# A change to a kernel

A Trainium2 kernel in raw Bass. Each change is traced through the code before it is run; then its result is given, and at the end why.

## The inputs

The reference program's inputs, by name, type and shape:

~~~text
L0_attn_hidden_states: float32 [2, 1024, 512]
L0_attn_Wq: float32 [4096, 512]
L0_attn_Wk: float32 [1024, 512]
L0_attn_Wv: float32 [1024, 512]
L0_attn_Wo: float32 [512, 4096]
L0_ffn_Wq: float32 [64, 512]
L0_ffn_Wr: float32 [48, 64]
L0_ffn_aux_keys: float32 [128, 64]
L0_ffn_aux_values: float32 [128, 512]
L0_ffn_Wvd: float32 [32, 512]
L0_ffn_Wvu: float32 [512, 32]
L0_ffn_Wu1: float32 [128, 512]
L0_ffn_bu1: float32 [128]
L0_ffn_Wu2: float32 [1, 128]
L0_ffn_bu2: float32 [1]
L0_ffn_gate_w1: float32 []
L0_ffn_gate_bias: float32 []
L0_ffn_log_rel: float32 [128]
L1_attn_Wq: float32 [512, 512]
L1_attn_Wk: float32 [512, 128]
L1_attn_Wv: float32 [512, 128]
L1_attn_Wo: float32 [512, 512]
L1_ffn_W: float32 [512, 512]
L1_ffn_bias: float32 [512]
L1_ffn_A: float32 [16, 16, 512]
L1_ffn_Bf: float32 [16, 512, 16]
L1_ffn_coeffs: float32 [16]
L1_ffn_scales: float32 [16]
~~~

## The kernel

This version passes the check below. Parts that the changes do not touch are left out, as marked.

~~~python
from contextlib import ExitStack
import numpy as np
import concourse.bass as bass
from concourse import mybir
F = mybir.dt.float32
R = mybir.dt.float32r
BF = mybir.dt.bfloat16
ALU = mybir.AluOpType
ACT = mybir.ActivationFunctionType
AX = mybir.AxisListType
P = 128
B, S, E = 2, 1024, 512
NT = S // P
EC = E // P
H0, KV0, D0 = 32, 8, 128
GQ = H0 // KV0
KV1, D1 = 8, 16
NSLOT, BOT, RDIM, VB, TOPK = 128, 64, 48, 32, 8
LN_EPS = 1e-5
# ... lines 20 to 23 left out
CQ = 2 * P
HALF = S // 2
# ... lines 26 to 35 left out
def build(nc, a, out):
    ctx = ExitStack()
    with ctx:
        def sbuf(stack, name, shape, dt=F):
            return stack.enter_context(nc.sbuf_tensor(name, shape, dt))
        def sem(name):
            return ctx.enter_context(nc.semaphore(name))
# ... lines 43 to 47 left out
        bu1_c = sbuf(ctx, "bu1_c", [P, 1])
        wu2_c = sbuf(ctx, "wu2_c", [P, 1])
        scal_b = sbuf(ctx, "scal_b", [P, 4])
# ... lines 51 to 53 left out
        router = sbuf(ctx, "router", [P, 2 * P])
        auxvu = sbuf(ctx, "auxvu", [P, E])
        mv0 = sbuf(ctx, "mv0", [P, B * NT, 2])
        rstd0 = sbuf(ctx, "rstd0", [P, B * NT])
        half_norm = sbuf(ctx, "half_norm", [P, B * NT])
        cs1 = sbuf(ctx, "cs1", [P, NT, 2 * D1])
        xts = ExitStack()
        with xts:
            xT_hi = sbuf(xts, "xT_hi", [P, EC, S], R)
            xT_lo = sbuf(xts, "xT_lo", [P, EC, S], R)
        xgs = ExitStack()
        with xgs:
            x_s = sbuf(xgs, "x_s", [P, NT - 1, E])
            g_s = sbuf(xgs, "g_s", [P, NT - 1, E])
        p1 = sbuf(ctx, "p1", [P, 3, GQ, 512])
        sumT = sbuf(ctx, "sumT", [P, 2, S])
        acc = sbuf(ctx, "acc", [P, NT, E])
# ... lines 71 to 73 left out
        psum = ctx.enter_context(nc.psum_tensor("psum", [P, 8, 512], F))
        g0_dram = nc.dram_tensor("g0_scratch", [B * S, E], F, kind="Internal").ap()
# ... lines 76 to 101 stand in the diff
            sinT = sbuf(phx, "sinT", [P, S])
            raw = sbuf(phx, "raw", [P, HALF])
            swp = sbuf(phx, "swp", [P, HALF])
            q_f = sbuf(phx, "q_f", [P, HALF])
            k_f = sbuf(phx, "k_f", [P, S])
            wq_hi = sbuf(phx, "wq_hi", [P, GQ, 512], R)
            wq_lo = sbuf(phx, "wq_lo", [P, GQ, 512], R)
# ... lines 109 to 114 stand in the diff
            qT_lo = sbuf(phx, "qT_lo", [P, GQ, S], R)
            pha = ExitStack()
            with pha:
# ... lines 118 to 120 left out
                queryT = sbuf(pha, "queryT", [P, S])
                zb = sbuf(pha, "zb", [P, S])
                zt = sbuf(pha, "zt", [P, S])
# ... lines 124 to 128 left out
                ex_a = sbuf(pha, "ex_a", [P, NT, E])
                above = sbuf(pha, "above", [P, 1520])
                xn = sbuf(pha, "xn", [P, NT, E])
            phb = ExitStack()
# ... lines 133 to 144 left out
        with phd:
            phc = ExitStack()
            with phc:
# ... lines 148 to 153 left out
                g_last = sbuf(phc, "g_last", [P, E])
            kT1 = sbuf(phd, "kT1", [P, 3, S], R)
            wo1 = sbuf(phd, "wo1", [P, EC, E])
            qTa = sbuf(phd, "qTa", [P, NP1, S], R)
            qTb = sbuf(phd, "qTb", [P, 2 * NP1, S], R)
            nm1 = sbuf(phd, "nm1", [P, 2, 2, 2, NT])
            nmn = sbuf(phd, "nmn", [P, 2, NT, 2])
            rc1 = sbuf(phd, "rc1", [P, 2 * GQ * S // P])
            junk = sbuf(phd, "junk", [P, 4, 512], BF)
            o_st = sbuf(phd, "o_st", [P, 2, 512])
            y_sb = sbuf(phd, "y_sb", [P, NY, E])
            gx = sbuf(phd, "gx", [P, NT, E])
            q1 = sbuf(phd, "q1", [P, NT, E])
            k1 = sbuf(phd, "k1", [P, NT, KV1 * D1])
            bias_b = sbuf(phd, "bias_b", [P, E])
# ... lines 169 to 171 left out
            ctxT = sbuf(phd, "ctxT", [P, EC, S])
            ra = sbuf(phd, "ra", [P, QK1])
            rb = sbuf(phd, "rb", [P, QK1])
# ... lines 175 to 181 stand in the diff
            "g0_ready", "g0_stored",
            "tabs_loaded", "w_loaded0", "w_loaded1", "w_hi_done", "w_ready", "prep_psum", "raw_ready", "swapped", "roped",
# ... lines 184 to 202 left out
        def hilo(pe, dst, lhs, rhs, start=True, stop=True):
# ... lines 204 to 265 left out
        def staged(n, kind):
            src = w_st[:, n % 2, :]
# ... lines 268 to 287 left out
        NKM, NQM = 3, 4
# ... lines 289 to 307 left out
        def ring_orders():
# ... lines 309 to 311 left out
            for g in range(NQ1):
                for c in range(CH):
                    gn, cn = ahead(g, c)
                    if gn < NQ1:
                        kr += [("S", gn, cn, j) for j in range(GQ)]
                    q = qm_turn(g, c)
                    if q:
                        qr += [("S", q[0], q[1], q[2] + j) for j in range(GQ)]
# ... lines 320 to 333 left out
        block = ctx.enter_context(nc.Block())
# ... lines 335 to 357 stand in the diff
                I0, L0 = NI * b, NL * b
# ... lines 359 to 371 left out
                for k in range(NY):
# ... lines 373 to 381 stand in the diff
                load_item(6)
                sp.wait_ge(s["g0_ready"], b + 1)
                g0b = g0_dram.rearrange("(b t p) e -> b p t e", b=B, p=P)[b, :, :, :]
                sp.dma_start(g0b, xn[:]).then_inc(s["g0_stored"], 16)
# ... lines 386 to 398 left out
                for h in range(2):
                    cs = slice(2 * h, 2 * h + 2)
# ... lines 401 to 406 left out
                sp.dma_start(bias_b[:], a["bias1"].partition_broadcast(P)[:, 0, :]).then_inc(s["bias_loaded"], 16)
# ... lines 408 to 413 left out
                for g in range(NQ1):
                    for half in range(2):
# ... lines 416 to 419 left out
                        cols = slice(512 * half, 512 * half + 512)
# ... lines 421 to 448 left out
            for k in range(NY):
                sp.wait_ge(s[f"y_stored{k}"], ONE + 4 * NT * B)
            sp.wait_ge(s["g0_stored"], 16 * B)
        @block.gpsimd
        def _(pool):
            give_credit(pool, "gpsimd")
            pool.memset(router[:], 0.0).then_inc(s["consts"], 1)
# ... lines 456 to 458 left out
            pool.memset(pr_ones[:], 1.0)
            pool.memset(ones[:], 1.0)
            pool.drain()
# ... lines 462 to 470 left out
            pool.affine_select(out=row64[:], in_=row64[:], compare_op=ALU.not_equal, fill=1.0, base=-BOT,
                               pattern=[[0, 1]], channel_multiplier=1)
# ... lines 473 to 480 stand in the diff
                    _, kind, _, j = ITEMS[n]
# ... lines 482 to 484 left out
                def rope(n):
                    _, kind, g, j, half = LUMPS[n]
                    cols = slice(HALF * half, HALF * half + HALF)
                    pool.wait_ge(s["raw_ready"], L0 + n + 1)
                    if kind == "k":
                        need(pool, "k_ready", 2 * (KV0 * b + g))
                        dst = k_f[:, cols]
                    else:
                        need(pool, "q_ready", Q0 + Q_ORDER[g, j, half])
                        dst = q_f[:]
                    pool.tensor_tensor(dst, raw[:], cosT[:, cols], ALU.mult).then_inc(s["cos_mul"], 1)
                    pool.wait_ge(s["swapped"], 32 * (L0 + n + 1))
                    pool.tensor_tensor(swp[:], swp[:], sinT[:, cols], ALU.mult).then_inc(s["rope_mul"], 1)
                    pool.wait_ge(s["rope_mul"], L0 + n + 1)
                    pool.tensor_tensor(dst, dst, swp[:], ALU.add).then_inc(s["roped"], 1)
                def q_rest(n):
                    _, _, g, j, half = LUMPS[n]
                    cols = slice(HALF * half, HALF * half + HALF)
# ... lines 503 to 510 stand in the diff
                        .then_inc(s["xn_ready"], 1)
                split_lo(0)
                pool.wait_ge(s["wa_hi_done"], b + 1)
# ... lines 514 to 519 stand in the diff
                rope(1)
                split_lo(4)
# ... lines 522 to 531 left out
                def residual(t):
                    pool.wait_ge(s["oproj_evac"], NU * (b + 1) - NT + t + 1)
                    pool.tensor_tensor(acc[:, t, :], acc[:, t, :], g_s[:, t, :], ALU.mult).then_inc(s["x1_mul"], 1)
                    pool.wait_ge(s["x1_mul"], (NT - 1) * b + t + 1)
                    pool.tensor_tensor(acc[:, t, :], acc[:, t, :], x_s[:, t, :], ALU.add).then_inc(s["x1_sum"], 1)
                def w1_split(n):
                    c, cols = n // 2, slice(W1_STEP * (n % 2), W1_STEP * (n % 2) + W1_STEP)
                    if n % 4 == 0:
                        pool.wait_ge(s[f"w1_loaded{n // 4}"], 32 * (b + 1))
                    pool.tensor_copy(w1_hi[:, c, cols], w1_f[:, c, cols]).then_inc(s["w1_hi_done"], 1)
# ... lines 542 to 544 left out
                def rstd1(lo, hi):
                    pool.wait_ge(s["x1_stats"], NT * b + hi)
                    pool.tensor_tensor(rs1[:, lo:hi], rs1[:, lo:hi], minus_half[:, 0:hi - lo], ALU.pow).then_inc(s["x1_rstd"], 1)
# ... lines 548 to 567 left out
                def k_stack(g, ts, done):
                    n = ts.stop - ts.start
                    src = k1[:].rearrange("p t (g d) -> p t g d", d=D1)[:, ts, g, :]
                    dst = k_st[:, g % 2, ts, :, :]
# ... lines 572 to 575 left out
                    pool.drain()
# ... lines 577 to 580 left out
                def q_parts(g, ts):
                    src = q1[:].rearrange("p t (g j d) -> p t g j d", j=GQ, d=D1)[:, ts, g, :, :]
                    return src, q_st[:, g % 2, ts, :, :]
                def q_stack_hi(g, ts):
                    src, dst = q_parts(g, ts)
# ... lines 586 to 588 left out
                def q_stack_lo(g, ts, done):
                    src, dst = q_parts(g, ts)
                    pool.drain()
# ... lines 592 to 594 left out
                def mask_diagonal(g, c):
                    pool.wait_ge(s["km_exp"], NKR * b + K_RING["S", g, c, GQ - 1] + 1)
# ... lines 597 to 600 left out
                def max_rows(g, p):
# ... lines 602 to 604 left out
                    pool.drain()
                    pool.tensor_scalar(nmn[:, p, :, :], m, -1.0, None, ALU.mult)
                    pool.drain()
                    pool.tensor_copy(heads[:, :, :, MX], nmn[:, p, :, :])
                    pool.drain()
                    pool.tensor_tensor(heads[:, :, :, MX + 1], nmn[:, p, :, :], heads[:, :, :, MX].bitcast(F), ALU.subtract)\
                        .then_inc(s["nm_ready"], 1)
                def normalize(n):
                    pool.wait_ge(s["recip_spread"], 16 * 2 * GQ * (NPR * b + n + 1))
                    for half in range(2):
                        cols = slice(512 * half, 512 * half + 512)
# ... lines 616 to 651 left out
        @block.tensor
        def _(pe):
# ... lines 654 to 677 stand in the diff
                    pe.wait_ge(s["xn_ready"], base + t + 1)
                    pe.wait_ge(s["xT_lo_done"], ONE + base + max(t - 1, 0))
                    for c in range(EC):
                        last = pe.matmul(bank(t % 2)[:, c * P:(c + 1) * P], src[:, t, c * P:(c + 1) * P], ident[:],
# ... lines 682 to 686 left out
                M, O, TA, TB = 7, 6, 4, 5
# ... lines 688 to 691 left out
                def lump(n):
# ... lines 693 to 696 left out
                    for c in range(EC):
                        last = hilo(pe, bank(M), (w[0][:, c * P:(c + 1) * P], w[1][:, c * P:(c + 1) * P]),
                                    xT(c, HALF * half, HALF * half + HALF), c == 0, c == EC - 1)
                    last.then_inc(s["prep_psum"], 1)
                    m_user[0] = (s["raw_ready"], L0 + n + 1)
                for t in range(NT):
# ... lines 703 to 708 stand in the diff
                    for c in range(EC):
                        last = hilo(pe, bank(4 + h), (wa_hi[:, c, P:2 * P], wa_lo[:, c, P:2 * P]),
# ... lines 711 to 714 left out
                pe.wait_ge(s["query_done"], 2 * (b + 1))
                for t in range(NT):
# ... lines 717 to 722 stand in the diff
                                    xT(c, 512 * h, 512 * h + 512), c == 0, c == EC - 1)
# ... lines 724 to 726 left out
                for t in range(NT):
                    last = pe.matmul(psum[:, 2 + t // 4, (t % 4) * P:(t % 4 + 1) * P], sc[:, t, :], ident[:],
# ... lines 729 to 734 stand in the diff
                lump(3)
                pe.wait_ge(s["eT_done"], b + 1)
                def aux(t):
                    if t >= 4:
                        pe.wait_ge(s["g0_lin"], ONE + NT * b + t - 3)
                    pe.matmul(bank(2 + t % 4), eT[:, t, :], auxvu[:], start=True, stop=True).then_inc(s["aux_psum"], 1)
# ... lines 741 to 746 left out
                def scores(t):
# ... lines 748 to 755 left out
                    for bi, part in enumerate((slots[0:4], slots[4:])):
# ... lines 757 to 760 left out
                        dst = psum[:, 2 * (t % 2) + bi, 0:n * P]
# ... lines 762 to 852 left out
                def stack_T(x):
# ... lines 854 to 868 left out
                    for i in range(4):
                        t = 4 * half + i
                        src = k_st[:, g % 2, t, :, :] if what == "K" else q_st[:, g % 2, t, 2 * p:2 * p + 2, :]
# ... lines 872 to 893 left out
                def pv1(g, c):
                    i, q0, w = k_chunks()[c]
                    half = q0 // 512
                    if c in DIAG:
                        pe.wait_ge(s["p_masked"], len(DIAG) * (NQ1 * b + g) + DIAG.index(c) + 1)
                    else:
                        pe.wait_ge(s["km_exp"], K0 + K_RING["S", g, c, GQ - 1] + 1)
                    if i == 0:
                        pe.wait_ge(s["pv1_evac"], ONE + P0 + 2 * g + half)
                    at = q0 - 512 * half
                    for j in range(GQ):
                        last = pe.matmul(psum[VS * j:VS * (j + 1), Y1, at:at + w], v_st[:, i, g, :], p1[:, c % 3, j, 0:w],
                                         start=(i == 0), stop=(i == 4 * half + 3))
                    if i == 4 * half + 3:
                        last.then_inc(s["pv1_psum"], 1)
# ... lines 909 to 946 left out
                for g in range(NQ1):
                    for c in range(CH):
# ... lines 949 to 957 left out
                        for j in range(GQ):
                            if nxt[0] < NQ1:
# ... lines 960 to 968 stand in the diff
                    for t in range(YT, NT):
                        y_part(t, c)
        @block.scalar
        def _(act):
# ... lines 973 to 984 stand in the diff
                def hi_of(t, base):
                    act.wait_ge(s["xT_psum"], base + t + 1)
                    act.activation(xT_hi[:, :, t * P:(t + 1) * P], psum[:, t % 2, :].rearrange("p (c n) -> p c n", c=EC),
                                   ACT.Copy).then_inc(s["xT_hi_done"], 1)
                I0, L0, Q0, N0, C0, U0 = NI * b, NL * b, NQ * b, NS * b, NC * b, NU * b
                M, O, TA, TB = 7, 6, 4, 5
                def w_hi(n):
# ... lines 992 to 1003 left out
                    act.activation(w_slot(kind, j)[0], staged(n, kind), ACT.Copy).then_inc(s["w_hi_done"], 1)
                def raw_copy(n):
# ... lines 1006 to 1008 left out
                    act.activation(raw[:], psum[:, M, :], ACT.Copy).then_inc(s["raw_ready"], 1)
                def q_hi(n):
# ... lines 1011 to 1013 left out
                    act.activation(qT_hi[:, j, HALF * half:HALF * half + HALF], q_f[:], ACT.Copy).then_inc(s["q_hi_done"], 1)
                def k_hi(g, copy):
                    act.wait_ge(s["roped"], L0 + LUMP_OF["k", g, 0, 1] + 1)
                    need(act, "scores_ready", N0 + TG * g)
# ... lines 1018 to 1025 stand in the diff
                    if t == 1:
                        act.wait_ge(s["y_ready"], ONE + NT * b)
                        w_hi(0)
                    if t == 3:
                        act.wait_ge(s["wa_loaded"], 16 * (b + 1))
                        act.activation(wa_hi[:], wa_f[:], ACT.Copy).then_inc(s["wa_hi_done"], 1)
                    if t in (5, 6):
                        w_hi(t - 4)
# ... lines 1034 to 1039 stand in the diff
                                          psum[:, bk, :].rearrange("p (t k n) -> p t k n", t=2, k=2)[:, :, 0, :], ACT.Copy)
                last.then_inc(s["sc_done"], 1)
                w_hi(4)
                for h in range(2):
                    cols = slice(512 * h, 512 * h + 512)
                    act.wait_ge(s["z_psum"], 2 * b + h + 1)
# ... lines 1046 to 1051 stand in the diff
                for t in range(NT):
                    last = act.activation(sc[:, t, :], rep[:, t, :], ACT.Exp, bias=sma[:, 6, t:t + 1])
# ... lines 1054 to 1057 left out
                act.activation(eT[:].rearrange("p t n -> p (t n)"),
                               psum[:, 2:4, :].rearrange("p a n -> p (a n)"), ACT.Copy).then_inc(s["eT_done"], 1)
# ... lines 1060 to 1064 left out
                for t in range(NT):
                    act.wait_ge(s["g0_lin"], ONE + NT * b + t + 1)
                    act.activation(ex_a[:, t, :], xn[:, t, :], ACT.Tanh, scale=0.5).then_inc(s["g0_exp"], 1)
# ... lines 1068 to 1074 left out
                def exp(t):
                    act.wait_ge(s["negmax_ready"], N0 + t + 1)
                    need(act, "t_full", 2 * (N0 + t - 2))
                    act.activation(probs[:, t % 3, :], psum[:, 2 * (t % 2):2 * (t % 2) + 2, :]
                                   .rearrange("p a n -> p (a n)")[:, 0:KEYS], ACT.Exp, bias=stat[:, 0, t % 4:t % 4 + 1],
                                   accum_out=stat[:, 1, t % 4:t % 4 + 1]).then_inc(s["exp_done"], 1)
# ... lines 1081 to 1091 left out
                def o_hi(c):
                    act.wait_ge(s["pv_done"], C0 + c + 1)
                    need(act, "oproj_psum", U0 + c // 2)
                    cols = slice(CQ * (c % 2), CQ * (c % 2) + CQ)
                    act.activation(oT_hi[:, cols], psum[:, O, cols], ACT.Copy).then_inc(s["o_hi_done"], 1)
# ... lines 1097 to 1143 left out
                def stack_evac(x):
                    what, g, p, half = x
                    cols = slice(512 * half, 512 * half + 512)
                    dst = {"K": kT1[:, g % 3, cols], "T1": qTa[:, p, cols], "T2": qTb[:, 2 * (g % 2) + p, cols]}[what]
                    n = K_RING[x]
                    act.wait_ge(s["km_psum"], K0 + n + 1)
                    act.activation(dst, psum[:, KM + n % NKM, :], ACT.Copy).then_inc(s["km_exp"], 1)
# ... lines 1151 to 1155 left out
                def out_evac(g, half):
                    act.wait_ge(s["pv1_psum"], P0 + 2 * g + half + 1)
                    act.wait_ge(s[f"o_moved{half}"], moved(b, g))
                    act.activation(o_st[:, half, :], psum[:, Y1, :], ACT.Copy).then_inc(s["pv1_evac"], 1)
# ... lines 1160 to 1177 left out
        def _(dve):
            give_credit(dve, "vector")
# ... lines 1180 to 1224 stand in the diff
                    dve.tensor_tensor(xT_lo[:, :, t * P:(t + 1) * P], psum[:, t % 2, :].rearrange("p (c n) -> p c n", c=EC),
                                      xT_hi[:, :, t * P:(t + 1) * P].bitcast(F), ALU.subtract).then_inc(s["xT_lo_done"], 1)
                I0, L0, Q0, N0, C0, U0 = NI * b, NL * b, NQ * b, NS * b, NC * b, NU * b
                M, O, TA, TB = 7, 6, 4, 5
                def k_lo(g, copy):
                    n = 2 * (KV0 * b + g) + copy
                    dve.wait_ge(s["k_hi_done"], n + 1)
# ... lines 1232 to 1257 stand in the diff
                dve.drain()
                for t in range(NT):
                    dve.match_replace(rep[:, t, :], top8[:, t, :], sc[:, t, :], -3.0e38)
                dve.drain()
                dve.tensor_tensor(rep[:], rep[:], sc[:], ALU.is_equal)
                dve.drain()
                for i, bk in enumerate((0, 1, 4, 5)):
                    dve.scalar_tensor_tensor(rep[:, 2 * i:2 * i + 2, :], rep[:, 2 * i:2 * i + 2, :], NEG,
                                             psum[:, bk, :].rearrange("p (t k n) -> p t k n", t=2, k=2)[:, :, 1, :],
                                             ALU.mult, ALU.add)
                dve.drain()
                dve.tensor_reduce(mx, rep[:], AX.X, ALU.max, negate=True).then_inc(s["att_in"], 1)
                dve.wait_ge(s["z_ready"], 2 * (b + 1))
                dve.tensor_scalar(zt[:], zt[:], GELU_A, 1.0, ALU.mult, ALU.add)
                dve.drain()
                dve.tensor_tensor(zt[:], zt[:], zb[:], ALU.mult).then_inc(s["gelu_in"], 1)
                dve.wait_ge(s["att_exp"], b + 1)
                dve.tensor_reduce(ssum, sc[:], AX.X, ALU.add)
                dve.wait_ge(s["gelu_exp"], b + 1)
                dve.scalar_tensor_tensor(zt[:], zt[:], 1.0, zb[:], ALU.add, ALU.mult).then_inc(s["gelu_out"], 1)
                k_lo(0, 0)
                dve.wait_ge(s["learned_psum"], b + 1)
                dve.tensor_scalar(sig, psum[:, O, 0:NT], 0.5, scal_b[:, 0:1], ALU.mult, ALU.add).then_inc(s["gate_in"], 1)
                dve.drain()
# ... lines 1282 to 1285 left out
                dve.drain()
                dve.tensor_tensor(u, u, hn, ALU.add)
                dve.drain()
                dve.tensor_scalar(u, u, 0.0, 5.0, ALU.max, ALU.min)
                dve.drain()
                dve.tensor_scalar(u, u, 0.5, 1.0 / 1.5, ALU.subtract, ALU.mult)
                dve.drain()
                dve.tensor_scalar(u, u, 0.0, 1.0, ALU.max, ALU.min)
                dve.drain()
                dve.tensor_scalar(u, u, scal_b[:, 1:2], scal_b[:, 2:3], ALU.mult, ALU.add).then_inc(s["gate_in"], 1)
                dve.wait_ge(s["gate_exp"], 2 * b + 2)
                dve.tensor_scalar(gate, u, 0.5, 0.5, ALU.mult, ALU.add)
                dve.drain()
                dve.tensor_scalar(tmp, gate, 0.05, None, ALU.is_ge)
                dve.drain()
                dve.tensor_tensor(gate, gate, tmp, ALU.mult)
                dve.drain()
                dve.tensor_tensor(coef, coef, gate, ALU.mult)
                dve.drain()
# ... lines 1305 to 1309 left out
                for t in range(NT):
                    dve.wait_ge(s["aux_psum"], NT * b + t + 1)
                    dve.scalar_tensor_tensor(xn[:, t, :], psum[:, 2 + t % 4, :], coef[:, t:t + 1], xn[:, t, :],
                                             ALU.mult, ALU.add).then_inc(s["g0_lin"], 1)
# ... lines 1314 to 1317 left out
                dve.drain()
                def negmax(t):
# ... lines 1320 to 1323 left out
                    dve.tensor_tensor(sl, sl, m, ALU.add).then_inc(s["masked"], 1)
# ... lines 1325 to 1328 left out
                def recip(t):
                    dve.wait_ge(s["exp_done"], N0 + t + 1)
                    dve.reciprocal(stat[:, 2, t % 4:t % 4 + 1], stat[:, 1, t % 4:t % 4 + 1]).then_inc(s["recip_ready"], 1)
                def t_lo(t):
                    for k in range(2):
                        n = 4 - k
                        dve.wait_ge(s["t_hi_done"], 2 * (N0 + t) + k + 1)
                        dst = (slice(None), (t // 2) % 2, slice(4 * k, 4 * k + n), slice((t % 2) * P, (t % 2 + 1) * P))
                        dve.tensor_tensor(pT_lo[dst], psum[:, TA + k, 0:n * P].rearrange("p (k n) -> p k n", k=n),
                                          pT_hi[dst].bitcast(F), ALU.subtract).then_inc(s["t_evac"], 1)
                def o_lo(c):
                    dve.wait_ge(s["o_hi_done"], C0 + c + 1)
                    cols = slice(CQ * (c % 2), CQ * (c % 2) + CQ)
                    dve.tensor_tensor(oT_lo[:, cols], psum[:, O, cols], oT_hi[:, cols].bitcast(F), ALU.subtract)\
                        .then_inc(s["o_lo_done"], 1)
                def v_lo_of(p):
                    for f in range(V_FILLS):
                        dve.wait_ge(s["v_hi_done"], V_FILLS * (KV0 // 2 * b + p) + f + 1)
                        sl = (slice(None), slice(2 * f, 2 * f + 2), slice(None))
                        dve.scalar_tensor_tensor(v_lo[sl], psum[:, M if f % 2 == 0 else O, :].rearrange("p (k n) -> p k n", k=2), 0.5,
                                          v_hi[sl].bitcast(F), ALU.mult, ALU.subtract).then_inc(s["v_evac"], 1)
# ... lines 1350 to 1356 left out
                def stats1(t):
                    dve.bn_stats(st1[:, t, :], acc[:, t, :])
                    dve.drain()
                    dve.bn_aggr(mv1[:, t, :], st1[:, t, :])
                    dve.drain()
                    dve.tensor_scalar(rs1[:, t:t + 1], mv1[:, t, 1:2], LN_EPS, None, ALU.add).then_inc(s["x1_stats"], 1)
                def xn1(t):
                    if t in (0, 4, 6, 7):
                        dve.wait_ge(s["x1_rstd"], 4 * b + (0, 4, 6, 7).index(t) + 1)
                    dve.tensor_scalar(gx[:, t, :], acc[:, t, :], mv1[:, t, 0:1], rs1[:, t:t + 1],
                                      ALU.subtract, ALU.mult).then_inc(s["xn_ready"], 1)
# ... lines 1368 to 1391 left out
                dve.drain()
# ... lines 1393 to 1397 left out
                dve.drain()
                dve.wait_ge(s["xx_loaded"], 32 * (b + 1))
                dve.tensor_tensor(end, end, x_last[:], ALU.add)
                dve.drain()
                stats1(NT - 1)
                def qkv_out(u):
# ... lines 1404 to 1415 left out
                    dve.drain()
                    dve.tensor_tensor(q1[:, u, :], ra[:, 0:E], rb[:, 0:E], ALU.add)
                    dve.tensor_tensor(k1[:, u, :], ra[:, E:QK1], rb[:, E:QK1], ALU.add).then_inc(s["qkv_evac"], 1)
# ... lines 1419 to 1421 left out
                    dve.tensor_tensor(g_lin[:, u % 2, :], psum[:, 6 + u % 2, :], bias_b[:], ALU.add).then_inc(s["ffn_lin"], 1)
                def silu(u):
                    dve.wait_ge(s["ffn_exp"], NT * b + u + 1)
                    dve.scalar_tensor_tensor(gx[:, u, :], g_exp[:, u % 2, :], 1.0, g_lin[:, u % 2, :],
                                             ALU.add, ALU.mult).then_inc(s["ffn_done"], 1)
# ... lines 1427 to 1435 left out
                dve.drain()
# ... lines 1437 to 1442 left out
                def maximum(g, p, e):
# ... lines 1444 to 1448 left out
                    src, dst = psum[:, QM + n % NQM, 0:w], nm1[:, p, h, k0 // 512, i:i + 1]
# ... lines 1450 to 1455 left out
                def max_rows(g, p):
                    dve.wait_ge(s["qm_max"], Q1 + Q_RING["S", g, p, 2 * CH - 1] + 1)
                    dve.tensor_tensor(nm1[:, p, :, 0, 4:NT], nm1[:, p, :, 0, 4:NT], nm1[:, p, :, 1, 4:NT], ALU.max)\
                        .then_inc(s["nm_max"], 1)
                def sum_recip(n):
                    dve.wait_ge(s["sums_in"], 16 * (NPR * b + n + 1))
                    dve.reciprocal(rc1[:], rc1[:]).then_inc(s["recip1"], 1)
                def divide_half(n, half):
                    cols = slice(512 * half, 512 * half + 512)
# ... lines 1465 to 1467 left out
                    dve.drain()
# ... lines 1469 to 1490 left out
                for t in range(NT):
# ... lines 1492 to 1498 left out
                    dve.drain()
                    dve.tensor_tensor(y_sb[:, t % NY, :], y_sb[:, t % NY, :], acc[:, t, :], ALU.add).then_inc(s["y_ready"], 1)
def tables():
# ... lines 1502 to 1510 left out
    cs1 = np.concatenate([np.cos(f1), np.cos(f1), -np.sin(f1), np.sin(f1)], 1) * r1
    cs1 = cs1.reshape(NT, P, 2 * D1).transpose(1, 0, 2)
# ... lines 1513 to 1519 left out
def layouts(i):
# ... lines 1521 to 1523 left out
    scal = np.zeros((1, 4), np.float32)
    scal[0, 0], scal[0, 1], scal[0, 2] = i["L0_ffn_bu2"][0], i["L0_ffn_gate_w1"], i["L0_ffn_gate_bias"]
# ... lines 1526 to 1560 left out
~~~

## The check

Each version is built for the chip and then run in the instruction-level simulator with its race detector on. The run must end, and the outputs must be finite and agree with the reference within bounds. A version can fail by a data race, a semaphore race, a deadlock, NaN or inf, wrong values, a read of memory that it has not written, or a refusal by the build. The simulator fills memory that was never written with NaN and refuses most reads of bytes that still belong to an earlier tile.

## Change 1, to the kernel above

~~~diff
--- before.py
+++ after.py
@@ -76,26 +76,6 @@
         sums_dram = nc.dram_tensor("sums_scratch", [B, KV1 // 2, 2 * GQ, S], F, kind="Internal").ap()
         recip_dram = nc.dram_tensor("recip_scratch", [B, KV1 // 2, 2 * GQ, S], F, kind="Internal").ap()
         weff_dram = nc.dram_tensor("weff_scratch", [P, EC * E], F, kind="Internal").ap()
-        pre = ExitStack()
-        with pre:
-            pr_keysT = sbuf(pre, "pr_keysT", [P, P])
-            pr_wr = sbuf(pre, "pr_wr", [P, P])
-            pr_wrT = sbuf(pre, "pr_wrT", [P, P])
-            pr_rkT = sbuf(pre, "pr_rkT", [P, P])
-            pr_avT = sbuf(pre, "pr_avT", [P, EC, P])
-            pr_wvdT = sbuf(pre, "pr_wvdT", [P, EC, P])
-            pr_wvuT = sbuf(pre, "pr_wvuT", [P, E])
-            pr_avd = sbuf(pre, "pr_avd", [P, P])
-            pr_a = sbuf(pre, "pr_a", [P, 2, E])
-            pr_b = sbuf(pre, "pr_b", [P, 2, E])
-            pr_w = sbuf(pre, "pr_w", [P, EC, E])
-            pr_cs = sbuf(pre, "pr_cs", [P, 2, 2])
-            pr_mix = sbuf(pre, "pr_mix", [P, 2])
-            pr_x = sbuf(pre, "pr_x", [P, B * NT, E])
-            pr_st = sbuf(pre, "pr_st", [P, B * NT, 6])
-            pr_sm = sbuf(pre, "pr_sm", [P, 8 * B * NT])
-            pr_mh = sbuf(pre, "pr_mh", [P, B * NT])
-            pr_ones = sbuf(pre, "pr_ones", [P, P])
         phx = ExitStack()
         with phx:
             cosT = sbuf(phx, "cosT", [P, S])
@@ -109,6 +89,26 @@
             wkv_hi = sbuf(phx, "wkv_hi", [P, EC, 2 * D0], R)
             wkv_lo = sbuf(phx, "wkv_lo", [P, EC, 2 * D0], R)
             w_st = sbuf(phx, "w_st", [P, 2, 512])
+            pre = ExitStack()
+            with pre:
+                pr_keysT = sbuf(pre, "pr_keysT", [P, P])
+                pr_wr = sbuf(pre, "pr_wr", [P, P])
+                pr_wrT = sbuf(pre, "pr_wrT", [P, P])
+                pr_rkT = sbuf(pre, "pr_rkT", [P, P])
+                pr_avT = sbuf(pre, "pr_avT", [P, EC, P])
+                pr_wvdT = sbuf(pre, "pr_wvdT", [P, EC, P])
+                pr_wvuT = sbuf(pre, "pr_wvuT", [P, E])
+                pr_avd = sbuf(pre, "pr_avd", [P, P])
+                pr_a = sbuf(pre, "pr_a", [P, 2, E])
+                pr_b = sbuf(pre, "pr_b", [P, 2, E])
+                pr_w = sbuf(pre, "pr_w", [P, EC, E])
+                pr_cs = sbuf(pre, "pr_cs", [P, 2, 2])
+                pr_mix = sbuf(pre, "pr_mix", [P, 2])
+                pr_x = sbuf(pre, "pr_x", [P, NT, E])
+                pr_st = sbuf(pre, "pr_st", [P, B * NT, 6])
+                pr_sm = sbuf(pre, "pr_sm", [P, 8 * B * NT])
+                pr_mh = sbuf(pre, "pr_mh", [P, B * NT])
+                pr_ones = sbuf(pre, "pr_ones", [P, P])
             kT_hi = sbuf(phx, "kT_hi", [P, 2, KEYS], R)
             kT_lo = sbuf(phx, "kT_lo", [P, 2, KEYS], R)
             qT_hi = sbuf(phx, "qT_hi", [P, GQ, S], R)
@@ -175,7 +175,7 @@
             g_lin = sbuf(phd, "g_lin", [P, 2, E])
             g_exp = sbuf(phd, "g_exp", [P, 2, E])
         s = {n: sem(n) for n in (
-            "consts", "pro_loaded", "pro_x", "pro_mm", "pro_evac", "pro_act", "pro_stats", "pro_pow", "pro_weff",
+            "consts", "pro_loaded", "pro_x0", "pro_x1", "pro_x2", "pro_var", "pro_mm", "pro_evac", "pro_act", "pro_stats", "pro_pow", "pro_weff",
             "x_loaded", "wa_loaded", "wa_hi_done", "wa_lo_done", "xn_ready", "xT_psum", "xT_hi_done", "xT_lo_done",
             "z_psum", "z_ready", "gelu_in", "gelu_out", "learned_psum", "gelu_exp", "query_psum", "query_done", "router_psum", "sc_done", "gate_in",
             "gate_exp", "att_in", "att_exp", "eT_psum", "eT_done", "aux_psum", "g0_lin", "g0_exp",
@@ -335,23 +335,23 @@
         @block.sync
         def _(sp):
             give_credit(sp, "sync")
-            x_view = a["x"].rearrange("(t p) e -> p t e", p=P)
-            sp.dma_start(pr_x[:], x_view).then_inc(s["pro_x"], 16)
-            pro = [(pr_keysT[:], a["keysT"]), (pr_wr[:], a["wr"]), (pr_wrT[:], a["wrT"]),
-                   (pr_avT[:], a["avT"]), (pr_wvdT[:], a["wvdT"]), (pr_wvuT[:], a["wvuT"]),
-                   (pr_a[:], a["lora_a"]), (pr_b[:], a["lora_b"]), (pr_w[:], a["w_ffn1"]), (pr_cs[:], a["mix"]),
-                   (cs1[:], a["cs1"]),
-                   (bu1_c[:], a["bu1"]), (wu2_c[:], a["wu2"]),
-                   (scal_b[:], a["scal"].partition_broadcast(P)[:, 0, :])]
-            for dst, src in pro:
-                sp.dma_start(dst, src).then_inc(s["pro_loaded"], 16)
-            sp.wait_ge(s["consts"], 1)
-            sp.dma_start(router[BOT:BOT + 1, 0:P], a["log_rel"]).then_inc(s["pro_loaded"], 16)
-            sp.dma_start(router[BOT:BOT + 1, P:2 * P], a["log_rel"]).then_inc(s["pro_loaded"], 16)
-            sp.wait_ge(s["pro_evac"], 4 + EC)
-            sp.dma_start(weff_dram, pr_w[:].rearrange("p c e -> p (c e)")).then_inc(s["pro_weff"], 16)
-            sp.wait_ge(s["pro_weff"], 16)
-            sp.wait_ge(s["pro_stats"], 5)
+            x0 = a["x3"][0, :, :].rearrange("(t p) e -> p t e", p=P)
+            for k in range(2):
+                sp.dma_start(xn[:, 4 * k:4 * k + 4, :], x0[:, 4 * k:4 * k + 4, :]).then_inc(s[f"pro_x{k}"], 16)
+            def prologue_loads():
+                pro = [(pr_keysT[:], a["keysT"]), (pr_wr[:], a["wr"]), (pr_wrT[:], a["wrT"]),
+                       (pr_avT[:], a["avT"]), (pr_wvdT[:], a["wvdT"]), (pr_wvuT[:], a["wvuT"]),
+                       (pr_cs[:], a["mix"]),
+                       (pr_a[:], a["lora_a"]), (pr_b[:], a["lora_b"]), (pr_w[:], a["w_ffn1"]),
+                       (cs1[:], a["cs1"]),
+                       (bu1_c[:], a["bu1"]), (wu2_c[:], a["wu2"]),
+                       (scal_b[:], a["scal"].partition_broadcast(P)[:, 0, :])]
+                for dst, src in pro:
+                    sp.dma_start(dst, src).then_inc(s["pro_loaded"], 16)
+                sp.wait_ge(s["consts"], 1)
+                sp.dma_start(router[BOT:BOT + 1, 0:P], a["log_rel"]).then_inc(s["pro_loaded"], 16)
+                sp.dma_start(router[BOT:BOT + 1, P:2 * P], a["log_rel"]).then_inc(s["pro_loaded"], 16)
+                sp.dma_start(pr_x[:], a["x3"][1, :, :].rearrange("(t p) e -> p t e", p=P)).then_inc(s["pro_x2"], 16)
             for b in range(B):
                 xb = a["x3"][b, :, :].rearrange("(t p) e -> p t e", p=P)
                 w_src = {"q": a["wq"], "k": a["wk"], "v": a["wv"], "o": a["wo"]}
@@ -373,9 +373,14 @@
                     sp.wait_ge(s[f"y_stored{k}"], ONE + 4 * NT * b)
                 sp.dma_start(cosT[:], a["cosT"]).then_inc(s["tabs_loaded"], 16)
                 sp.dma_start(sinT[:], a["sinT"]).then_inc(s["tabs_loaded"], 16)
+                if b == 0:
+                    prologue_loads()
                 load_item(2)
                 load_item(3)
                 load_item(4)
+                if b == 0:
+                    sp.wait_ge(s["pro_evac"], 4 + EC)
+                    sp.dma_start(weff_dram, pr_w[:].rearrange("p c e -> p (c e)")).then_inc(s["pro_weff"], 16)
                 for n in range(PRE_LUMPS):
                     swap(n)
                 load_item(5)
@@ -473,8 +478,11 @@
             pool.drain()
             pool.memset(pr_mh[:], -0.5).then_inc(s["consts"], 1)
             pool.wait_ge(s["consts"], 2)
-            pool.wait_ge(s["pro_stats"], 1)
-            pool.tensor_tensor(rstd0[:], pr_sm[:, 0:B * NT], pr_mh[:], ALU.pow).then_inc(s["pro_pow"], 1)
+            def rstd_of(n):
+                pool.wait_ge(s["pro_var"], n + 1)
+                cols = slice(NT * n, NT * n + NT)
+                pool.tensor_tensor(rstd0[:, cols], pr_sm[:, cols], pr_mh[:, cols], ALU.pow).then_inc(s["pro_pow"], 1)
+            rstd_of(0)
             for b in range(B):
                 I0, L0, Q0 = NI * b, NL * b, NQ * b
                 def split_lo(n):
@@ -503,8 +511,9 @@
                     pool.wait_ge(s["q_hi_done"], Q0 + Q_ORDER[g, j, half] + 1)
                     pool.tensor_tensor(qT_lo[:, j, cols], q_f[:], qT_hi[:, j, cols].bitcast(F), ALU.subtract)\
                         .then_inc(s["q_ready"], 1)
-                pool.wait_ge(s["pro_pow"], 1)
-                pool.wait_ge(s["x_loaded"], 16 * (b + 1))
+                if b > 0:
+                    pool.wait_ge(s["pro_pow"], 2)
+                    pool.wait_ge(s["x_loaded"], 16 * b)
                 for t in range(NT if b > 0 else 0):
                     n = NT * b + t
                     pool.tensor_scalar(xn[:, t, :], xn[:, t, :], mv0[:, n, 0:1], rstd0[:, n:n + 1], ALU.subtract, ALU.mult)\
@@ -514,6 +523,8 @@
                 pool.tensor_tensor(wa_lo[:], wa_f[:], wa_hi[:].bitcast(F), ALU.subtract).then_inc(s["wa_lo_done"], 1)
                 split_lo(1)
                 split_lo(2)
+                if b == 0:
+                    rstd_of(1)
                 pool.wait_ge(s["tabs_loaded"], 32 * (b + 1))
                 rope(0)
                 split_lo(3)
@@ -654,24 +665,22 @@
             give_credit(pe, "tensor")
             bank = lambda i: psum[:, i, :]
             pe.wait_ge(s["consts"], 2)
-            pe.wait_ge(s["pro_loaded"], 16 * 16)
-            pe.matmul(bank(0)[:, 0:P], pr_wrT[:], pr_keysT[:], start=True, stop=True).then_inc(s["pro_mm"], 1)
-            for c in range(EC):
-                last = pe.matmul(bank(1)[:, 0:P], pr_wvdT[:, c, :], pr_avT[:, c, :], start=(c == 0), stop=(c == EC - 1))
-            last.then_inc(s["pro_mm"], 1)
-            pe.wait_ge(s["pro_evac"], 2)
-            pe.matmul(bank(2)[:, 0:P], pr_wr[:], pr_rkT[:], start=True, stop=True).then_inc(s["pro_mm"], 1)
-            pe.matmul(bank(3), pr_avd[:], pr_wvuT[:], start=True, stop=True).then_inc(s["pro_mm"], 1)
-            pe.wait_ge(s["pro_act"], 1)
-            for c in range(EC):
-                for k in range(2):
-                    last = pe.matmul(bank(4 + c), pr_a[:, k, c * P:(c + 1) * P], pr_b[:, k, :],
-                                     start=(k == 0), stop=(k == 1))
+            def prologue():
+                pe.wait_ge(s["pro_loaded"], 16 * 16)
+                pe.matmul(bank(0)[:, 0:P], pr_wrT[:], pr_keysT[:], start=True, stop=True).then_inc(s["pro_mm"], 1)
+                for c in range(EC):
+                    last = pe.matmul(bank(1)[:, 0:P], pr_wvdT[:, c, :], pr_avT[:, c, :], start=(c == 0), stop=(c == EC - 1))
                 last.then_inc(s["pro_mm"], 1)
-            pe.wait_ge(s["pro_act"], 3)
-            pe.wait_ge(s["pro_evac"], 4)
-            pe.matmul(bank(2)[:, 0:2], pr_ones[:], pr_sm[:, 6 * B * NT:6 * B * NT + 2], start=True, stop=True)\
-                .then_inc(s["pro_mm"], 1)
+                pe.wait_ge(s["pro_evac"], 2)
+                pe.matmul(bank(2)[:, 0:P], pr_wr[:], pr_rkT[:], start=True, stop=True).then_inc(s["pro_mm"], 1)
+                pe.matmul(bank(3), pr_avd[:], pr_wvuT[:], start=True, stop=True).then_inc(s["pro_mm"], 1)
+                pe.wait_ge(s["pro_stats"], 2)
+                for c in range(EC):
+                    for k in range(2):
+                        last = pe.matmul(bank(4 + c), pr_a[:, k, c * P:(c + 1) * P], pr_b[:, k, :],
+                                         start=(k == 0), stop=(k == 1))
+                    last.then_inc(s["pro_mm"], 1)
+                pe.wait_ge(s["pro_evac"], 4 + EC)
             for b in range(B):
                 need(pe, "km_exp", NKR * b)
                 def transposed(t, src, base):
@@ -703,6 +712,8 @@
                     transposed(t, xn, 2 * NT * b)
                 pe.wait_ge(s["xT_lo_done"], ONE + 2 * NT * b + NT)
                 pe.wait_ge(s["y_ready"], ONE + NT * b)
+                if b == 0:
+                    prologue()
                 lump(0)
                 pe.wait_ge(s["wa_lo_done"], b + 1)
                 for h in range(2):
@@ -717,6 +728,10 @@
                     last = pe.matmul(psum[:, rbank[t // 2], (t % 2) * 256:(t % 2) * 256 + 256], queryT[:, t * P:(t + 1) * P],
                                      router[:], start=True, stop=True)
                 last.then_inc(s["router_psum"], 1)
+                if b == 0:
+                    pe.wait_ge(s["pro_act"], 1)
+                    pe.matmul(bank(O)[:, 0:2], pr_ones[:], pr_sm[:, 6 * B * NT:6 * B * NT + 2], start=True, stop=True)\
+                        .then_inc(s["pro_mm"], 1)
                 for h in range(2):
                     for c in range(EC):
                         last = hilo(pe, bank(2 + h), (wa_hi[:, c, 0:P], wa_lo[:, c, 0:P]),
@@ -729,6 +744,7 @@
                                      start=True, stop=True, is_transpose=True)
                 last.then_inc(s["eT_psum"], 1)
                 pe.wait_ge(s["gelu_out"], b + 1)
+                pe.wait_ge(s["pro_stats"], 4)
                 for t in range(NT):
                     last = pe.matmul(psum[:, O, t:t + 1], zt[:, t * P:(t + 1) * P], wu2_c[:], start=True, stop=True)
                 last.then_inc(s["learned_psum"], 1)
@@ -960,9 +976,10 @@
                                 k_scores(*nxt, j)
                             if q:
                                 q_scores(q[0], q[1], q[2] + j)
+                            if j == 1:
+                                pv1(g, c)
                         if x_turn(g, c):
                             stack_T(x_turn(g, c))
-                        pv1(g, c)
                         if (g, c) in Y_AT:
                             y_part(*Y_AT[g, c])
                 for c in range(EC):
@@ -973,12 +990,6 @@
             give_credit(act, "scalar")
             act.wait_ge(s["consts"], 2)
             act.activation(ident_r[:], ident[:], ACT.Copy)
-            act.wait_ge(s["pro_stats"], 3)
-            act.activation(pr_sm[:, 7 * B * NT:7 * B * NT + 1], pr_sm[:, 0:1], ACT.Copy).then_inc(s["pro_act"], 1)
-            act.activation(pr_sm[:, 7 * B * NT + 1:7 * B * NT + 2], pr_sm[:, 0:1], ACT.Copy).then_inc(s["pro_act"], 1)
-            act.wait_ge(s["pro_stats"], 4)
-            act.activation(half_norm[:], pr_sm[:, B * NT:2 * B * NT], ACT.Ln, bias=1.0,
-                           accum_out=pr_sm[:, 6 * B * NT:6 * B * NT + 1]).then_inc(s["pro_act"], 1)
             def load_x(n):
                 act.dma_start(xn[:], a["x3"][n, :, :].rearrange("(t p) e -> p t e", p=P)).then_inc(s["x_loaded"], 16)
             for b in range(B):
@@ -1018,8 +1029,6 @@
                     act.activation(kT_hi[:, copy, :], k_f[:, P:S] if copy == 0 else k_f[:, 0:KEYS], ACT.Copy)\
                         .then_inc(s["k_hi_done"], 1)
                 act.wait_ge(s["ctx_ready"], ONE + NQ1 * b)
-                if b == 0:
-                    load_x(0)
                 act.dma_start(wa_f[:], a["wa"]).then_inc(s["wa_loaded"], 16)
                 for t in range(NT):
                     hi_of(t, 2 * NT * b)
@@ -1034,6 +1043,10 @@
                 raw_copy(0)
                 w_hi(3)
                 raw_copy(1)
+                if b == 0:
+                    act.wait_ge(s["pro_stats"], 3)
+                    act.activation(half_norm[:], pr_sm[:, B * NT:2 * B * NT], ACT.Ln, bias=1.0,
+                                   accum_out=pr_sm[:, 6 * B * NT:6 * B * NT + 1]).then_inc(s["pro_act"], 1)
                 act.wait_ge(s["router_psum"], b + 1)
                 for i, bk in enumerate((0, 1, 4, 5)):
                     last = act.activation(sc[:, 2 * i:2 * i + 2, :],
@@ -1046,6 +1059,9 @@
                     act.activation(zb[:, cols], psum[:, 2 + h, :], ACT.Identity, bias=bu1_c[:, 0:1])
                     act.activation(zt[:, cols], psum[:, 2 + h, :], ACT.Square, bias=bu1_c[:, 0:1]).then_inc(s["z_ready"], 1)
                 raw_copy(2)
+                if b == 0:
+                    act.wait_ge(s["pro_weff"], 16)
+                    act.wait_ge(s["pro_stats"], 4)
                 k_hi(0, 0)
                 k_hi(0, 1)
                 act.wait_ge(s["att_in"], b + 1)
@@ -1180,45 +1196,52 @@
             N2 = B * NT
             def sm(i, n=N2):
                 return pr_sm[:, i * N2:i * N2 + n]
-            dve.wait_ge(s["pro_x"], 16)
-            for t in range(N2):
-                dve.bn_stats(pr_st[:, t, :], pr_x[:, t, :])
-            dve.drain()
-            for t in range(N2):
-                dve.bn_aggr(mv0[:, t, :], pr_st[:, t, :])
-            dve.drain()
-            dve.tensor_scalar(sm(0), mv0[:, :, 1], LN_EPS, None, ALU.add).then_inc(s["pro_stats"], 1)
-            dve.memset(sm(6, 2), 0.0)
-            dve.wait_ge(s["pro_loaded"], 16 * 16)
-            dve.tensor_tensor(pr_mix[:], pr_cs[:, :, 0], pr_cs[:, :, 1], ALU.mult)
-            dve.drain()
-            for k in range(2):
-                last = dve.tensor_scalar(pr_b[:, k, :], pr_b[:, k, :], pr_mix[:, k:k + 1], None, ALU.mult)
-                last.then_inc(s["pro_stats"], 1)
-            dve.wait_ge(s["pro_pow"], 1)
-            dve.tensor_tensor(sm(2), rstd0[:], rstd0[:], ALU.mult)
-            dve.drain()
-            dve.tensor_tensor(sm(1), sm(2), mv0[:, :, 1], ALU.mult).then_inc(s["pro_stats"], 1)
-            dve.wait_ge(s["pro_mm"], 1)
-            dve.tensor_copy(pr_rkT[:], psum[:, 0, 0:P]).then_inc(s["pro_evac"], 1)
-            dve.wait_ge(s["pro_mm"], 2)
-            dve.tensor_copy(pr_avd[:], psum[:, 1, 0:P]).then_inc(s["pro_evac"], 1)
-            dve.wait_ge(s["pro_mm"], 3)
-            dve.tensor_scalar(router[0:BOT, 0:P], psum[0:BOT, 2, 0:P], float(RDIM) ** -0.5, None, ALU.mult)
-            dve.tensor_scalar(router[0:BOT, P:2 * P], pr_keysT[0:BOT, :], float(BOT) ** -0.5, None, ALU.mult)\
-                .then_inc(s["pro_evac"], 1)
-            dve.wait_ge(s["pro_mm"], 4)
-            dve.tensor_copy(auxvu[:], psum[:, 3, :]).then_inc(s["pro_evac"], 1)
-            for c in range(EC):
-                dve.wait_ge(s["pro_mm"], 5 + c)
-                dve.tensor_tensor(pr_w[:, c, :], psum[:, 4 + c, :], pr_w[:, c, :], ALU.add).then_inc(s["pro_evac"], 1)
-            dve.wait_ge(s["pro_mm"], 5 + EC)
-            dve.tensor_scalar(sm(3, 1), psum[:, 2, 0:1], 1.0 / (B * S), 1e-6, ALU.mult, ALU.add)
-            dve.drain()
-            dve.reciprocal(sm(4, 1), sm(3, 1))
-            dve.drain()
-            dve.tensor_scalar(half_norm[:], half_norm[:], sm(4, 1), 0.5, ALU.mult, ALU.mult).then_inc(s["pro_stats"], 1)
-            dve.drain()
+            def variances(n):
+                for t in range(NT):
+                    if n == 0 and t % 4 == 0:
+                        dve.wait_ge(s[f"pro_x{t // 4}"], 16)
+                    dve.bn_stats(pr_st[:, NT * n + t, :], xn[:, t, :] if n == 0 else pr_x[:, t, :])
+                dve.drain()
+                for t in range(NT):
+                    dve.bn_aggr(mv0[:, NT * n + t, :], pr_st[:, NT * n + t, :])
+                dve.drain()
+                cols = slice(NT * n, NT * n + NT)
+                dve.tensor_scalar(pr_sm[:, cols], mv0[:, cols, 1], LN_EPS, None, ALU.add).then_inc(s["pro_var"], 1)
+            def prologue():
+                dve.memset(sm(6, 2), 0.0)
+                dve.wait_ge(s["pro_loaded"], 16 * 16)
+                dve.tensor_tensor(pr_mix[:], pr_cs[:, :, 0], pr_cs[:, :, 1], ALU.mult)
+                dve.drain()
+                for k in range(2):
+                    dve.tensor_scalar(pr_b[:, k, :], pr_b[:, k, :], pr_mix[:, k:k + 1], None, ALU.mult).then_inc(s["pro_stats"], 1)
+                dve.wait_ge(s["pro_mm"], 1)
+                dve.tensor_copy(pr_rkT[:], psum[:, 0, 0:P]).then_inc(s["pro_evac"], 1)
+                dve.wait_ge(s["pro_mm"], 2)
+                dve.tensor_copy(pr_avd[:], psum[:, 1, 0:P]).then_inc(s["pro_evac"], 1)
+                dve.wait_ge(s["pro_mm"], 3)
+                dve.tensor_scalar(router[0:BOT, 0:P], psum[0:BOT, 2, 0:P], float(RDIM) ** -0.5, None, ALU.mult)
+                dve.tensor_scalar(router[0:BOT, P:2 * P], pr_keysT[0:BOT, :], float(BOT) ** -0.5, None, ALU.mult)\
+                    .then_inc(s["pro_evac"], 1)
+                dve.wait_ge(s["pro_mm"], 4)
+                dve.tensor_copy(auxvu[:], psum[:, 3, :]).then_inc(s["pro_evac"], 1)
+                for c in range(EC):
+                    dve.wait_ge(s["pro_mm"], 5 + c)
+                    dve.tensor_tensor(pr_w[:, c, :], psum[:, 4 + c, :], pr_w[:, c, :], ALU.add).then_inc(s["pro_evac"], 1)
+                dve.wait_ge(s["pro_x2"], 16)
+                variances(1)
+                dve.wait_ge(s["pro_pow"], 2)
+                dve.tensor_tensor(sm(2), rstd0[:], rstd0[:], ALU.mult)
+                dve.drain()
+                dve.tensor_tensor(sm(1), sm(2), mv0[:, :, 1], ALU.mult).then_inc(s["pro_stats"], 1)
+            def mean_variance():
+                dve.wait_ge(s["pro_mm"], 5 + EC)
+                dve.tensor_scalar(sm(3, 1), psum[:, 6, 0:1], 1.0 / (B * S), 1e-6, ALU.mult, ALU.add)
+                dve.drain()
+                dve.reciprocal(sm(4, 1), sm(3, 1))
+                dve.drain()
+                dve.tensor_scalar(half_norm[:], half_norm[:], sm(4, 1), 0.5, ALU.mult, ALU.mult).then_inc(s["pro_stats"], 1)
+                dve.drain()
+            variances(0)
             for b in range(B):
                 def lo_of(t, base):
                     dve.wait_ge(s["xT_hi_done"], base + t + 1)
@@ -1232,26 +1255,28 @@
                     dve.tensor_tensor(kT_lo[:, copy, :], k_f[:, P:S] if copy == 0 else k_f[:, 0:KEYS],
                                       kT_hi[:, copy, :].bitcast(F), ALU.subtract).then_inc(s["k_ready"], 1)
                 hn = sma[:, 10, :]
-                dve.tensor_copy(hn, half_norm[:].rearrange("p (b t) -> p b t", b=B)[:, b, :])
                 if b == 0:
                     dve.wait_ge(s["pro_pow"], 1)
-                    dve.wait_ge(s["x_loaded"], 16)
                 for t in range(NT):
                     if b == 0:
                         dve.tensor_scalar(xn[:, t, :], xn[:, t, :], mv0[:, t, 0:1], rstd0[:, t:t + 1], ALU.subtract, ALU.mult)\
                             .then_inc(s["xn_ready"], 1)
                     if b > 0:
-                        lo_of(t, 0 + 2 * NT * b)
+                        lo_of(t, 2 * NT * b)
                     elif t > 0:
                         lo_of(t - 1, 0)
                 if b == 0:
                     lo_of(NT - 1, 0)
+                    prologue()
                 sig, u, gate, ssum, coef, mx = sma[:, 1, :], sma[:, 2, :], sma[:, 3, :], sma[:, 4, :], sma[:, 5, :], sma[:, 6, :]
                 tmp = sma[:, 7, :]
                 for h in range(2):
                     dve.wait_ge(s["query_psum"], 2 * b + h + 1)
                     dve.tensor_scalar(queryT[:, 512 * h:512 * h + 512], psum[:, 4 + h, :], row64[:], None, ALU.add)\
                         .then_inc(s["query_done"], 1)
+                if b == 0:
+                    mean_variance()
+                dve.tensor_copy(hn, half_norm[:].rearrange("p (b t) -> p b t", b=B)[:, b, :])
                 dve.wait_ge(s["sc_done"], b + 1)
                 for t in range(NT):
                     dve.max(top8[:, t, :], sc[:, t, :])
~~~

### Trace

1. Hunks in order.
- Allocation: the `pre` stack moves from before `phx` to inside it, after `w_st`; `pr_x` shrinks from 16 to 8 tiles.
- Semaphores: `pro_x` becomes `pro_x0`, `pro_x1`, `pro_x2`; `pro_var` is new.
- SP: batch 0 of x goes straight into `xn` in halves. `prologue_loads()` follows the tables, the `weff_dram` store follows `load_item(4)`, and the waits on `pro_weff` and `pro_stats` 5 go.
- Pool: `rstd_of(0)` and `rstd_of(1)`; `x_loaded` is waited for at 16*b.
- PE: the prologue moves after the transposes, the ones matmul goes to bank O=6, learned waits for `pro_stats` 4, and `pv1` moves to j == 1.
- ACT: two Copies and `load_x(0)` go, Ln moves, and waits stand before `k_hi(0, 0)`.
- DVE: `variances`, `prologue`, `mean_variance`; the `hn` copy moves later.

2. What does `pre` overlay now? Bytes per partition: four [P,P] tiles 2048; avT, wvdT, wvuT 6144 → 8192; avd → 8704; a and b → 16896; w → 25088; cs and mix 24 → 25112; x 16384 → 41496; st 384, sm 512, mh 64, ones 512 → 42968. The buffers after it: KEYS is 896 from `k_f[:, P:S]`, so kT_hi and kT_lo take 7168 each, qT_hi and qT_lo 16384 each, 47104 in all. Even with small padding, `pre` ends inside qT_lo. `xn`, `sma` and `wa_f` in `pha` lie above it, and `cosT`, `raw`, `w_st`, `wq_*` below. No growth in space.

3. Who first overwrites `pre`? `k_hi(0, 0)` on ACT, behind `pro_weff` 16 and `pro_stats` 4. The store read pr_w: covered by 16. PE's ones matmul read pr_ones and pr_sm; DVE waits for `pro_mm` 9 before the fourth `pro_stats`. Pool read pr_mh in `rstd_of(1)`; DVE's `pro_pow` 2 precedes the third. DVE's reads of pr_x and pr_keysT precede that as well. kT_lo comes after `k_hi_done`, qT_lo after `q_hi_done`. The body of the first `q_hi` call is partly left out; its printed source q_f needs a q lump, and the ACT order shown puts k_hi before any printed q work.

4. Counts. `pro_loaded`: 14 list entries plus 2 router rows = 16, times 16. `pro_evac`: rkT 1, avd 2, router 3, auxvu 4, pr_w 5 to 8; PE and SP wait for 4+EC = 8. `pro_mm`: 2, then 4, then 4 lora groups = 8, ones = 9 = 5+EC. `pro_stats`: pr_b 1 and 2, sm(1) 3, half_norm 4. `pro_act`: only Ln, 1. `pro_pow` and `pro_var` reach 2. All match.

5. x for batch 0: each half has its own semaphore, and a DMA's data has landed only at the full 16; DVE waits for `pro_x0` at t=0 and `pro_x1` at t=4. `bn_stats`, drain, `bn_aggr`, drain, then the in-place normalization after `pro_pow` 1. Same-engine read after write has drains. For batch 1, the single load of xn makes `x_loaded` 16, and Pool's 16*b is 16. That `load_x` call is left out, but with `load_x(0)` gone the count agrees.

6. Pool in batch 1 reads mv0 and rstd0 columns 8 to 15: mv0 is ordered by `pro_var` 2, rstd0 by its own `pro_pow` 2 wait. pr_sm columns 8:16, 16:32 and 96:98 are disjoint. Column 97 is zeroed by the memset and column 96 filled by Ln, so the two-column matmul reads written bytes.

7. PSUM. Does the PE prologue hit bank 0 or 1 while the last transpose is read? PE waits for `xT_lo_done` ONE+NT, and each lo follows its hi. Bank 2 is evacuated at `pro_evac` 3, banks 4 to 7 by 8, before lump(0) uses bank 7 and query uses 4 and 5. The ones matmul uses bank 6; DVE reads `psum[:, 6, 0:1]`; learned overwrites it only after `pro_stats` 4. The Trainium skill wants two engines kept apart per bank and quadrant, and these waits do so.

8. Deadlock in the new prologue? SP issues the loads after `consts` 1 and tables, before `load_item(2)`. DVE finishes all eight lo steps, then prologue(); PE finishes its transposes, then prologue(). Pool does split_lo(0) to (2) before `rstd_of(1)`, so SP can get through `load_item(4)`, and PE's `wa_lo_done` is met. DVE's `variances(1)` needs `pro_x2`, already issued. Pool then ropes; ACT passes raw_copy(1) and Ln; PE passes `pro_act` 1.

9. Question inside that: is lump(1) issued before PE's `pro_act` wait? ACT's raw_copy(1) precedes Ln. The old ACT also did raw_copy(1) before `router_psum` and the z evacuation. The call lies in left-out lines (711 to 714 or 724 to 726); four lines between the query matmul and the `query_done` wait leave room for it, and lump(2) belongs with raw_copy(2) after z. No cycle is shown.

10. Other late reads. `bu1_c` is read by ACT after `pro_stats` 3, behind DVE's `pro_loaded` wait; `scal_b` by DVE after its own wait. The `hn` copy follows mean_variance's final drain in batch 0, and its reader u+hn is several drains on. `weff_dram` readers are in left-out lines. SP's `g0_ready` wait depends on ACT's tanh, which follows ACT's `pro_weff` wait, so any load after that point is ordered.

11. `pv1` at j == 1. Program order before: scores j 0..3 for `ahead`, `stack_T`, pv1. Now: j 0, 1, pv1, j 2, 3. It runs once per (g,c), since the j loop is unconditional. Its wait `K_RING["S", g, c, GQ - 1] + 1` names scores issued in an earlier iteration. p1 has three slots by c%3: the first trip of iteration c still has pv1(c-1) before it, so scores for c+1 or c+2 still follow the pv1 that freed their slot. Y1 stays apart from the three KM and four QM banks.

12. Could `pv1_evac` or `p_masked` now depend on j 2, 3 of the same iteration? With i == 0 it waits for the previous half's out_evac, whose pv1 was an iteration earlier. If ACT issues out_evac after exps of the current iteration's j 2, 3, it hangs. ACT's and Pool's loop order is left out, so no cycle can be shown.

13. Weighing: the riskiest new access is `k_hi(0, 0)` writing over `pre`, closed by `act.wait_ge(s["pro_weff"], 16)` and `act.wait_ge(s["pro_stats"], 4)`. The remaining doubt is a hang around the earlier `pv1`, which no printed line shows. The forecast is a pass.

Verdict before the run: it passes the check (chance of passing: 76 in 100).

### Result

The version passed the check.

## Why change 1 passed

A near version failed with a semaphore race:

~~~text
SemaphoreRace: DVE (I-40361) waits for semaphore $102 pro_x >= 16, which can be met by SP (I-58) (incremented it to 16) and also by SP (I-59) (incremented it to 32): on hardware the wait may pass after either.
~~~

From that version to this one:

~~~diff
--- before.py
+++ after.py
@@ -176,5 +176,5 @@
             g_exp = sbuf(phd, "g_exp", [P, 2, E])
         s = {n: sem(n) for n in (
-            "consts", "pro_loaded", "pro_x", "pro_var", "pro_mm", "pro_evac", "pro_act", "pro_stats", "pro_pow", "pro_weff",
+            "consts", "pro_loaded", "pro_x0", "pro_x1", "pro_x2", "pro_var", "pro_mm", "pro_evac", "pro_act", "pro_stats", "pro_pow", "pro_weff",
             "x_loaded", "wa_loaded", "wa_hi_done", "wa_lo_done", "xn_ready", "xT_psum", "xT_hi_done", "xT_lo_done",
             "z_psum", "z_ready", "gelu_in", "gelu_out", "learned_psum", "gelu_exp", "query_psum", "query_done", "router_psum", "sc_done", "gate_in",
@@ -338,5 +338,5 @@
             x0 = a["x3"][0, :, :].rearrange("(t p) e -> p t e", p=P)
             for k in range(2):
-                sp.dma_start(xn[:, 4 * k:4 * k + 4, :], x0[:, 4 * k:4 * k + 4, :]).then_inc(s["pro_x"], 16)
+                sp.dma_start(xn[:, 4 * k:4 * k + 4, :], x0[:, 4 * k:4 * k + 4, :]).then_inc(s[f"pro_x{k}"], 16)
             def prologue_loads():
                 pro = [(pr_keysT[:], a["keysT"]), (pr_wr[:], a["wr"]), (pr_wrT[:], a["wrT"]),
@@ -352,5 +352,5 @@
                 sp.dma_start(router[BOT:BOT + 1, 0:P], a["log_rel"]).then_inc(s["pro_loaded"], 16)
                 sp.dma_start(router[BOT:BOT + 1, P:2 * P], a["log_rel"]).then_inc(s["pro_loaded"], 16)
-                sp.dma_start(pr_x[:], a["x3"][1, :, :].rearrange("(t p) e -> p t e", p=P)).then_inc(s["pro_x"], 16)
+                sp.dma_start(pr_x[:], a["x3"][1, :, :].rearrange("(t p) e -> p t e", p=P)).then_inc(s["pro_x2"], 16)
             for b in range(B):
                 xb = a["x3"][b, :, :].rearrange("(t p) e -> p t e", p=P)
@@ -1200,5 +1200,5 @@
                 for t in range(NT):
                     if n == 0 and t % 4 == 0:
-                        dve.wait_ge(s["pro_x"], 16 * (t // 4 + 1))
+                        dve.wait_ge(s[f"pro_x{t // 4}"], 16)
                     dve.bn_stats(pr_st[:, NT * n + t, :], xn[:, t, :] if n == 0 else pr_x[:, t, :])
                 dve.drain()
@@ -1228,5 +1228,5 @@
                     dve.wait_ge(s["pro_mm"], 5 + c)
                     dve.tensor_tensor(pr_w[:, c, :], psum[:, 4 + c, :], pr_w[:, c, :], ALU.add).then_inc(s["pro_evac"], 1)
-                dve.wait_ge(s["pro_x"], 48)
+                dve.wait_ge(s["pro_x2"], 16)
                 variances(1)
                 dve.wait_ge(s["pro_pow"], 2)
~~~

Batch 0 of x now arrives in `xn` as two DMAs from SP with no wait between them, and DVE starts `bn_stats` on the first half before it waits for the second. The wait that opens tiles 0 to 3 must therefore prove that exactly the k = 0 DMA has landed.

The near version counted both halves on `pro_x`, with waits of `16 * (t // 4 + 1)`. Its message says that `pro_x >= 16` can be met by SP (I-58) or by SP (I-59). These are likely the two half loads.

The Trainium skill's DMA page gives the chip's reason. The writes of DMAs in flight are not ordered, and increments from two DMAs that share a semaphore can add up to 16 before either has fully landed, so `bn_stats` could read stale x. It asks for one semaphore per in-flight slot.

The passing version has that: `.then_inc(s[f"pro_x{k}"], 16)` pairs with `dve.wait_ge(s[f"pro_x{t // 4}"], 16)`, and the load of `pr_x` has `pro_x2`, awaited before `variances(1)`. Each semaphore has one DMA, and each wait asks for its full 16. `pro_loaded` may be shared by its 16 DMAs because the printed waits ask for the whole total, `16 * 16`. The simulator pass by itself settles nothing about the chip.

The trace in hindsight. The forecast was right. Step 5 decided the point the near version exposes: "each half has its own semaphore", with waits at the full 16. It did not say what a shared count would do, and step 13 ranked the reuse of `pre` as the riskiest access instead.

Step 8 is false in "SP issues the loads after `consts` 1": the 14 loads of `pro` are issued before `sp.wait_ge(s["consts"], 1)`. Only the two router rows and `pr_x` follow it. The absence of a cycle stands.

The place of lump(1) in step 9, the weff readers in step 10, how far `ahead` runs in step 11 and ACT's order in step 12 rested on left-out lines. The run ended without a reported race, which settles the doubts of steps 9 and 12 for the simulator.

To carry over. When one load is split into several DMAs that are in flight together and the consumer starts after the first part, check that each partial wait has a semaphore that only that DMA increments, or that every increment it does not count is ordered after the wait or after the increments it counts; a wait on the total leaves none uncounted.
